# A change to a kernel

A Trainium2 kernel in raw Bass. Each change is traced through the code before it is run; then its result is given, and at the end why.

## The inputs

From the reference program:

~~~python
kernel_name = 'mk_seq_postln_d1_jaxref_r8_310f0e'
~~~

The reference program's inputs, by name, type and shape:

~~~text
L0_attn_x: float32 [16, 512, 128]
L0_attn_Wq: float32 [128, 128]
L0_attn_Wk: float32 [128, 128]
L0_attn_Wv: float32 [128, 128]
L0_attn_Wo: float32 [128, 128]
L0_attn_G1: float32 [128, 8]
L0_attn_G2: float32 [8, 128]
L0_attn_gamma: float32 [128]
L0_attn_beta: float32 [128]
L0_attn_theta: float32 [16, 1, 8]
L0_ffn_router_w: float32 [8, 128]
L0_ffn_rg: float32 [8, 128, 512]
L0_ffn_ru: float32 [8, 128, 512]
L0_ffn_rd: float32 [8, 512, 128]
L0_ffn_sg: float32 [128, 1024]
L0_ffn_su: float32 [128, 1024]
L0_ffn_sd: float32 [1024, 128]
~~~

## The kernel

This version passes the check below. Parts that the changes do not touch are left out, as marked.

~~~python
import concourse.bass as bass
from concourse import mybir
from contextlib import ExitStack
f32 = mybir.dt.float32
f32r = mybir.dt.float32r
bf16 = mybir.dt.bfloat16
i32 = mybir.dt.int32
u32 = mybir.dt.uint32
ALU = mybir.AluOpType
ACT = mybir.ActivationFunctionType
AX = mybir.AxisListType
P = 128
D = 128
B, S = 16, 512
NC = S // P
T = 64
NS = S // T - 1
H, HD = 16, 8
# ... lines 19 to 25 left out
LATE = 3
NB = 6
DIRECT = 10
EARLY = B - LATE
GROUPS = [(0, 4), (4, 4), (8, 2)]
# ... lines 31 to 36 left out
def build(nc, x, wqk, wvg, g1t, g2, wo, gamma, beta, theta, rwt, rg, ru, rd, sg, su, sd, out):
# ... lines 38 to 40 left out
    with ctx:
        def sb(name, shape, dt=f32):
            return ctx.enter_context(nc.sbuf_tensor(name, shape, dt))
        def sem(name):
            return ctx.enter_context(nc.semaphore(name))
        xg_d = nc.dram_tensor("dispatched_rows", [SLOTS, RW], f32, kind="Internal").ap()
        sum_d = nc.dram_tensor("summed_rows", [NT, D], f32, kind="Internal").ap()
        sum_b = sum_d.rearrange("(b p c) d -> b p (c d)", b=B, p=P)
        x1_d = nc.dram_tensor("x1_rows", [LATE, P, NC * D], f32, kind="Internal").ap()
        ident = sb("ident", [P, P])
        causal = sb("causal", [P, T])
# ... lines 52 to 58 stand in the diff
        minus_half = sb("minus_half", [P, 8])
        gam = sb("gam", [P, D])
        bet = sb("bet", [P, D])
        empty = sb("empty", [P, CT * RW])
        zeros = sb("zeros", [P, D])
        theta_s = sb("theta_s", [P, 2])
        phase = sb("phase", [P, 1])
        COARSE, FINE = S // 32, 32
        PARTS = 2 * (COARSE + FINE)
        table = sb("table", [P, 2, S])
# ... lines 69 to 74 left out
        wqk_hi, wqk_lo = we_hi[:, 1, 0], we_lo[:, 1, 0]
# ... lines 76 to 79 left out
        xhi = xgT_hi[:, 1, 0:2 * S].rearrange("p (i n) -> p i n", i=2)
        xlo = xgT_lo[:, 1, 0:2 * S].rearrange("p (i n) -> p i n", i=2)
        sq = sb("sq", [P, 2, S])
        QT = sb("QT", [P, 2, 2, 2, 2 * P])
        KT = sb("KT", [P, 2, 2, S])
# ... lines 85 to 141 left out
        wraw = flat(QT).rearrange("p (e g n) -> p e g n", e=2, g=2)
        wd = flat(KT)[:, 0:2 * FR].rearrange("p (e f d) -> p e f d", e=2, f=FR // P)
# ... lines 144 to 160 left out
        EG2 = ctx.enter_context(nc.psum_tensor("energy_and_gate_banks", [P, 2, 512], f32))
        banks = [ctx.enter_context(nc.psum_tensor(f"bank{i}", [P, 512], f32)) for i in range(4)]
        PB, OB, SBK, GB, UB = banks[0:2], EG2[:, 0], banks[2], EG2[:, 1], banks[3]
        AV2 = EB2[:, :, 4 * T:8 * T]
# ... lines 165 to 170 stand in the diff
        pe_kt = sem("k_by_token")
        pe_E = sem("energies")
        pe_S = sem("state_summed")
        pe_av = sem("attention_out")
# ... lines 175 to 184 left out
        a_xhi = sem("xhi_ready"); a_silu = sem("silu_ready"); a_v = sem("v_ready"); a_th = sem("gate_ready")
        a_kt = sem("kt_ready"); a_out = sem("out_copied"); a_x1T = sem("x1T_ready"); a_tw = sem("route_tanh")
        v_xlo = sem("xlo_ready"); v_qk = sem("qk_turned"); v_mask = sem("energies_masked"); v_S = sem("state_masked")
        v_y = sem("gated"); v_bn = sem("stats"); v_ag = sem("moments"); v_lm = sem("means_negated"); v_ve = sem("variance_eps"); v_ln = sem("ln_steps")
# ... lines 189 to 194 left out
        g_q0 = (sem("first_q_by_head_first"), sem("first_q_by_head_second")); g_qm = (sem("q_by_head_first"), sem("q_by_head_second"))
# ... lines 196 to 206 left out
        def need(eng, s, value):
            if value > 0:
                eng.wait_ge(s, value)
        def last(n):
            return min(n, B - 1)
        def within(b, lo, hi):
            return lo <= b <= hi
# ... lines 214 to 224 left out
        def loads_of_q(b):
            return P * b + P // 2 if b >= 0 else 0
        def q_by_head(eng, par, g2, h, loaded):
            rows = slice(16 * h, 16 * h + 16)
            eng.dma_start(QM[rows, g2, h % 2].rearrange("p t c n -> p (t c n)"),
                          QT[rows, par, g2].rearrange("p t n -> p (t n)")).then_inc(loaded, 16)
        products = KT[:, 0].rearrange("p i (a b) -> p i a b", b=FINE)
# ... lines 232 to 237 left out
        def gates_before(b, c):
# ... lines 239 to 243 left out
            return 8 * SPARE + spare_turn(b, 0) + ((0, 0, 1, 2) if b == DIRECT + 2 else (1, 2, 2, 2) if b == B - 1 else (1, 1, 2, 2))[c]
        def masks_before_spare(b, k):
            if b == DIRECT + 2:
                return 8 * b + (3, 5)[k]
            return 8 * b + ((-1, 1) if b == B - 1 else (-1, 3))[k]
        def normed_by_act(b):
# ... lines 250 to 255 stand in the diff
            return (UB if n == 1 else PB[0])[:]
        def position_bank(b):
            if no_ffn(b):
                return (UB[:] if b < B - 1 else PB[1])[:, 0:8 * NC]
# ... lines 260 to 268 left out
        SPARE, RELOADED, AGAIN = DIRECT, DIRECT + 1, DIRECT + 2
        def rows_stored(b):
            return sum(16 if k < DIRECT + 4 else 32 for k in range(DIRECT + 2, b + 1) if k != B)
        EARLY_SUMS = [m for m in range(B) if m not in [late(i) for i in range(LATE)]]
        JOBS = [[(m, False) for m in EARLY_SUMS[0:3]]]
        for g in range(1, LATE):
            JOBS.append([(late(g - 1), True)] + [(m, False) for m in EARLY_SUMS[5 * g - 2:5 * g + 3]])
        JOBS.append([(late(LATE - 1), True)])
        FIRST_JOB = [sum(len(x) for x in JOBS[:g]) for g in range(LATE + 1)]
        ALL_JOBS = [j for x in JOBS for j in x]
# ... lines 279 to 285 stand in the diff
                sp.dma_start(dst, src).then_inc(ld_g, 16)
            for dst, src in [(bet[:], beta.rearrange("(o d) -> o d", o=1).broadcast_to([P, D])), (wo_s[:], wo), (rwt_s[:], rwt),
                             (gam[:], gamma.rearrange("(o d) -> o d", o=1).broadcast_to([P, D]))]:
                sp.dma_start(dst, src).then_inc(ld_w, 16)
            sp.wait_ge(ld_x, 16)
# ... lines 291 to 294 left out
            sp.wait_ge(c_pool, 1)
# ... lines 296 to 303 left out
            def step(b, par):
                if within(b, 0, 13):
# ... lines 306 to 309 left out
                if no_ffn(b) or b == B + 1:
                    need(sp, v_x1, 4 * (b - 1))
                    sp.dma_start(sum_b[b - 2].rearrange("p (c d) -> p c d", c=NC), x1[:, par, :, 0:D]).then_inc(sp_x1b, 16)
                    if b < DIRECT + 4:
                        sp.wait_ge(sp_x1b, rows_stored(b))
                        sp.dma_start(x1t[:, par].rearrange("p c d -> p (c d)"), sum_b[b - 2]).then_inc(m_x1[par], 16)
                    else:
# ... lines 317 to 329 stand in the diff
                    need(sp, v_qk, 4 * b + 6)
                    for g2 in (0, 1):
                        need(sp, pe_E, 8 * b + 4 * g2 + 4)
                        for h in range(4 if b == -1 else 8):
                            q_by_head(sp, 1 - par, g2, h, g_qm[g2])
                if b == B:
                    sp.wait_ge(pe_av, 4 * B)
                    sp.dma_start(sd_s, sd.rearrange("(f p) d -> p f d", p=P)).then_inc(sd_ld, 16)
                    load_weights(0, 0)
                    keep_sum(SPARE, DIRECT)
                if b == B + 1:
                    keep_sum(RELOADED, DIRECT + 1)
# ... lines 342 to 348 left out
            def step(e, par):
                if within(e, 0, E - 2):
# ... lines 351 to 389 left out
        def _(gp):
            g = nc.gpsimd
            g.memset(ident[:], 0.0).then_inc(c_id, 1)
            gp.wait_ge(c_id, 1)
            g.affine_select(out=ident[:], in_=ident[:], compare_op=ALU.not_equal, fill=1.0, base=0,
                            pattern=[[-1, P]], channel_multiplier=1).then_inc(c_id, 1)
# ... lines 396 to 408 stand in the diff
            g.memset(headmask[:], 1.0).then_inc(c_pool, 1)
            g.memset(minus_half[:], -0.5).then_inc(c_pool, 1)
            g.memset(seen[:], 0.0).then_inc(c_pool, 1)
            g.iota(iota8[:], [[0, 2 * NC], [1, 8]], base=0, channel_multiplier=0,
                   allow_small_or_imprecise_dtypes=True).then_inc(c_pool, 1)
            g.iota(eoff[:], [[0, NC], [CAP, 8]], base=0, channel_multiplier=0,
                   allow_small_or_imprecise_dtypes=True).then_inc(c_pool, 1)
            for n, rows in ((13, slice(0, T)), (14, slice(T, P))):
                gp.wait_ge(c_pool, n)
                g.affine_select(out=causal[rows], in_=causal[rows], compare_op=ALU.is_ge, fill=0.0, base=0,
                                pattern=[[1, T]], channel_multiplier=-1).then_inc(c_pool, 1)
            gp.wait_ge(c_pool, 15)
            g.affine_select(out=before_f, in_=before_f, compare_op=ALU.is_gt, fill=0.0, base=0,
                            pattern=[[1, P]], channel_multiplier=-1).then_inc(c_pool, 1)
            for n, rows in ((16, slice(0, T)), (17, slice(T, P))):
                hm = headmask[rows].rearrange("p t (h j) -> p t h j", h=4)
                gp.wait_ge(c_pool, n)
                g.affine_select(out=hm, in_=hm, compare_op=ALU.is_ge, fill=0.0, base=0,
                                pattern=[[0, 2], [-16, 4], [0, 8]], channel_multiplier=1).then_inc(c_pool, 1)
            for n, rows in ((18, slice(0, T)), (19, slice(T, P))):
                hm = headmask[rows].rearrange("p t (h j) -> p t h j", h=4)
                gp.wait_ge(c_pool, n)
                g.affine_select(out=hm, in_=hm, compare_op=ALU.is_ge, fill=0.0, base=15,
                                pattern=[[0, 2], [16, 4], [0, 8]], channel_multiplier=-1).then_inc(c_pool, 1)
            gp.wait_ge(c_pool, 20)
            g.iota(x1[:, 0, :, D], [[1, NC]], base=-2 * S, channel_multiplier=NC,
                   allow_small_or_imprecise_dtypes=True).then_inc(c_pool, 1)
            g.iota(x1[:, 1, :, D], [[1, NC]], base=-S, channel_multiplier=NC,
                   allow_small_or_imprecise_dtypes=True).then_inc(c_pool, 1)
# ... lines 438 to 444 stand in the diff
            gp.wait_ge(a_wvg, 1)
            g.tensor_tensor(wvg_lo, wvg_s, wvg_hi.bitcast(f32), ALU.subtract).then_inc(v_wvg, 1)
            gp.wait_ge(z_qm, 1)
            gp.wait_ge(v_qk, 2)
            for g2 in (0, 1):
                for h in range(4, 8):
                    q_by_head(gp, 0, g2, h, g_q0[g2])
            xg_r = xg_d.rearrange("(e p j) d -> e p (j d)", e=E, p=P)
            gp.wait_ge(ld_w, 4 * 16)
            def step(b, par):
                f = b + 1
                def first_rstd(n):
                    need(gp, v_ve, 2 * n - 1)
                    g.tensor_tensor(rs[:], ve[:], minus_half[:, 0:NC], ALU.pow).then_inc(g_r1, 1)
                    if normed_by_act(n):
                        need(gp, g_r1, n)
                        g.tensor_tensor(centred1[:], less_mean[:], rs[:], ALU.mult).then_inc(g_c1, 1)
                def split_shared(i):
# ... lines 463 to 465 left out
                    g.tensor_tensor(lo, sraw[i], hi.bitcast(f32), ALU.subtract).then_inc(s_w, 1)
# ... lines 467 to 483 left out
                def fill(e):
                    gp.dma_start(xg_r[e], empty[:]).then_inc(g_fill, 16)
                if b in (1, 2):
                    gp.wait_ge(c_pool, 25)
                    gp.wait_ge(g_qm[1], loads_of_q(b))
# ... lines 489 to 567 left out
                if within(b, 1, B):
# ... lines 569 to 571 left out
                    if normed_by_act(b):
                        need(gp, g_r2, b)
                        g.tensor_tensor(centred2[:], less_mean2[:], rr[:, 1 - par, 0], ALU.mult).then_inc(g_c2, 1)
# ... lines 575 to 585 left out
            def split(k, kp):
                for i in (0, 1):
# ... lines 588 to 590 left out
                    g.tensor_tensor(we_lo[:, kp, i], wraw[:, kp, i], we_hi[:, kp, i].bitcast(f32),
                                    ALU.subtract).then_inc(e_w, 1)
# ... lines 593 to 607 left out
            def group(g):
                for n in range(FIRST_JOB[g], FIRST_JOB[g] + len(JOBS[g])):
# ... lines 610 to 614 left out
                    nc.gpsimd.tensor_tensor(shift[:, i], minus_mean[:, i], rs3[:, i], ALU.mult).then_inc(m_s, 1)
            stage3(gp, group)
        @block.scalar
        def _(act):
            a = nc.scalar
            act.wait_ge(c_pool, 1)
            a.activation(warm[:], zeros[:, 0:1], ACT.Silu).then_inc(c_warm, 1)
            def clear(t, count):
# ... lines 623 to 632 stand in the diff
            def copy_out(b, c, par):
                need(act, pe_av, 4 * b + c + 1)
                need(act, pe_wo, b - 1)
                a.activation(oT[:, par, P * c:P * (c + 1)].rearrange("p (s n) -> p s n", s=2), AV2[:, :, T * c:T * (c + 1)],
                             ACT.Copy).then_inc(a_out, 1)
            def values(f, par, i):
                need(act, pe_vg, 2 * f + i + 1)
                need(act, pe_av, 4 * (f - 1))
                for c in (0, 1):
                    src = PB[i][:, 256 * c:256 * c + D].rearrange("p (j i d) -> p j i d", j=4, i=4)
                    a.activation(vp_view(par, 2 * i + c), src, ACT.Copy).then_inc(a_v, 1)
                need(act, v_y, f - 1)
                src = PB[i][:].rearrange("p (c n) -> p c n", c=2)[:, :, D:2 * D]
                dst = th[:, par].rearrange("p (c n) -> p c n", c=NC)[:, 2 * i:2 * i + 2]
                a.activation(dst, src, ACT.Tanh, scale=0.5).then_inc(a_th, 1)
            def shared_silu(b, f, q=None):
                q = shared_turn(b) if q is None else q
                if q is not None:
# ... lines 651 to 653 left out
                    a.activation(sf[:, n % SF], GB[:], ACT.Silu).then_inc(a_sf, 1)
            def hidden_hi(b, f, q=None):
                q = shared_turn(b) if q is None else q
                if q is not None:
# ... lines 658 to 661 left out
                    a.activation(hs_hi[:, f], sf[:, n % SF], ACT.Copy).then_inc(a_hh, 1)
            def copy_down(q):
                need(act, pe_dn, q + 1)
                need(act, pe_dT, q)
                a.activation(down_T(q), UB[:], ACT.Copy).then_inc(a_dT, 1)
# ... lines 667 to 678 left out
            def step(b, par):
                f, fp = b + 1, 1 - par
                front, core = within(b, -1, 14), within(b, 0, B - 1)
                def input_hi(n=f):
                    need(act, pe_xT, n + 1)
                    need(act, pe_vg, 2 * n)
                    a.activation(xhi[:, 0], input_bank(n), ACT.Copy).then_inc(a_xhi, 1)
                def rows_turned():
                    need(act, pe_x1T, b - 1)
                    a.activation(x1T[:], PB[1][:], ACT.Copy).then_inc(a_x1T, 1)
                def rows_hi():
                    need(act, a_x1T, b - 1)
                    a.activation(xhi[:, 1], x1T[:], ACT.Copy).then_inc(a_x1h, 1)
                def keys_by_token():
                    for i in (0, 1):
                        need(act, pe_kt, 2 * f + i + 1)
                        need(act, pe_S, NS * (f - 1))
                        a.activation(Kt[:, fp, 2 * i:2 * i + 2], PB[i][:].rearrange("p (c n) -> p c n", c=2),
                                     ACT.Copy).then_inc(a_kt, 1)
                def opening():
# ... lines 699 to 704 left out
                    a.activation(wvg_s[:, D:2 * D], PB[1][:, 0:D], ACT.Copy).then_inc(a_g, 1)
                    act.wait_ge(a_g, 1)
                    a.activation(wvg_hi, wvg_s, ACT.Copy).then_inc(a_wvg, 1)
# ... lines 708 to 714 left out
                def first_blocks():
# ... lines 716 to 730 left out
                    if b == 0:
                        act.wait_ge(c_pool, 25)
                        a.activation(before[:], before_f, ACT.Copy).then_inc(a_bf, 1)
# ... lines 734 to 738 left out
                def with_feed_forward():
# ... lines 740 to 742 left out
                    if b > 2:
# ... lines 744 to 749 left out
                        silu(f, fp, 0)
                    else:
                        silu(f, fp, 0)
# ... lines 753 to 756 left out
                    silu(f, fp, 1)
                    hidden_hi(b, 0)
                    shared_silu(b, 1)
                    second_choice(b, par)
# ... lines 761 to 771 stand in the diff
                    hidden_hi(b, 4)
                    copy_out(b, 2, par)
                    shared_silu(b, 5)
                    values(f, fp, 1)
                    hidden_hi(b, 5)
# ... lines 777 to 781 left out
                def with_spare_pairs():
                    s0, s1 = spare_turn(b, 0), spare_turn(b, 1)
                    if b == DIRECT + 2:
# ... lines 785 to 792 left out
                    silu(f, fp, 0)
                    if b == DIRECT + 2:
# ... lines 795 to 854 left out
            def spread_silu(r, f):
# ... lines 856 to 860 left out
                a.activation(sf[:, f % 2], (GB[:], EB2[:, 0])[f % 2], ACT.Silu).then_inc(a_sf, 1)
# ... lines 862 to 865 left out
            a.activation(xhi[:, 1], OB[:], ACT.Copy).then_inc(a_x1h, 1)
# ... lines 867 to 869 left out
            a.activation(x1T[:], PB[1][:], ACT.Copy).then_inc(a_x1T, 1)
# ... lines 871 to 877 left out
            a.activation(xhi[:, 1], OB[:], ACT.Copy).then_inc(a_x1h, 1)
            act.wait_ge(pe_x1T, B)
            a.activation(x1T[:], PB[1][:], ACT.Copy).then_inc(a_x1T, 1)
# ... lines 881 to 883 left out
            def split_late(r, n):
                need(act, m_x1T, n)
                a.activation(x1T[:], PB[1][:], ACT.Copy).then_inc(m_a, 1)
                need(act, m_a, n)
                need(act, pe_up, 8 * r)
                a.activation(xhi[:, 1], x1T[:], ACT.Copy).then_inc(a_x1h, 1)
            def step(e, par):
                def split(k, kp, groups):
                    for i in groups:
# ... lines 893 to 896 left out
                        a.activation(xgT_hi[:, kp, P * t0:P * (t0 + n)], PB[(3 * kp + i) % 2][:, 0:P * n],
                                     ACT.Copy).then_inc(e_hi, 1)
                def group(n):
                    for f in range(4):
# ... lines 901 to 904 left out
                        a.activation(sq[:, f % 2, 0:w], EB[f % 2][:, 0:w], ACT.Silu).then_inc(e_silu, 1)
# ... lines 906 to 919 left out
            def group(g):
# ... lines 921 to 927 left out
                def shared_silu(f):
                    need(act, pe_gt, 8 * r + f + 1)
                    need(act, v_h, 8 * r + f - 1)
                    a.activation(sf[:, f % 2], (GB[:], EB2[:, 0])[f % 2], ACT.Silu).then_inc(a_sf, 1)
# ... lines 932 to 943 left out
                if within(g, 0, LATE - 2):
# ... lines 945 to 949 left out
        def _(dve):
# ... lines 951 to 956 left out
                dve.wait_ge(c_dve, n_c[0])
            dve.wait_ge(c_pool, 5)
            link(v.tensor_reduce(cosine[:], bits[:], AX.X, ALU.add))
            link(v.tensor_scalar(phase[:], cosine[:], 0.25, None, ALU.mult))
# ... lines 961 to 967 stand in the diff
                link(v.tensor_scalar(angle[:, 2 * COARSE + FINE * i:2 * COARSE + FINE * (i + 1)], pos_n, theta_s[:, i:i + 1], None,
                                     ALU.mult))
            angles = angle[:].unsqueeze(1).broadcast_to([P, 2, PARTS])
            link(v.scalar_tensor_tensor(turns[:], angles, 0.15915494309189535, shift_by[:], ALU.mult, ALU.add))
            link(v.tensor_scalar(turns[:], turns[:], MAGIC, None, ALU.add))
            link(v.tensor_scalar(turns[:], turns[:], MAGIC, None, ALU.subtract))
            for k, part in enumerate(TWO_PI):
                link(v.scalar_tensor_tensor(sines[:], turns[:], -part, angles if k == 0 else sines[:], ALU.mult, ALU.add))
            link(v.scalar_tensor_tensor(sines[:], shift_by[:], 6.283185307179586, sines[:], ALU.mult, ALU.add))
            v.tensor_scalar(sines[:], sines[:], PI_IN, -PI_IN, ALU.min, ALU.max).then_inc(v_ang, 1)
            dve.wait_ge(a_xhi, 1)
            v.tensor_tensor(xlo[:, 0], PB[0][:], xhi[:, 0].bitcast(f32), ALU.subtract).then_inc(v_xlo, 1)
            dve.wait_ge(c_sin, 1)
            by_place = table[:].rearrange("p i (a b) -> p i a b", b=FINE)
            def table_product(i):
                link(v.tensor_tensor(by_place[:, i], coarse[0][:, i], fine[1][:, i], ALU.mult))
            def table_sum(i):
                link(v.tensor_tensor(products[:, i], coarse[1][:, i], fine[0][:, i], ALU.mult))
                link(v.tensor_tensor(table[:, i], table[:, i], KT[:, 0, i], ALU.add))
            def turn(f, fp, i):
                dst = QT[:, fp, :, i] if i < 2 else KT[:, fp, i % 2]
                need(dve, a_silu, 4 * f + i + 1)
                need(dve, pe_av, 4 * (f - 1))
                if i < 2:
                    need(dve, g_qm[1], loads_of_q(f - 2))
                    if f == 2:
                        need(dve, g_q0[1], P // 2)
                activated, angles = sq[:, i % 2], table[:, i % 2]
                if i < 2:
                    activated, angles = (z.rearrange("p (g n) -> p g n", g=2) for z in (activated, angles))
                v.tensor_tensor(dst, activated, angles, ALU.mult).then_inc(v_qk, 1)
            def mask(b, par, c):
                if within(b, 0, B - 1):
                    need(dve, pe_av, 4 * b + c - 1)
                    for i in (0, 1):
                        need(dve, pe_E, 8 * b + 2 * c + i + 1)
                        v.tensor_tensor(EM[:, c % 2, i].rearrange("p (r h) n -> p r h n", r=2),
                                        (EG2, EB2)[i][:, :, 0:4 * T].rearrange("p r (h n) -> p r h n", h=4),
                                        causal[:].unsqueeze(1).unsqueeze(1).broadcast_to([P, 2, 4, T]), ALU.mult).then_inc(v_mask, 1)
            def mask_state(b, k):
                if within(b, 0, B - 1) and k < NS:
                    need(dve, pe_S, NS * b + k + 1)
                    need(dve, pe_av, 4 * (b - 1) + (k + 1) // 2 + 1)
                    v.tensor_tensor(SM[:, k, 0:64], SBK[:, 0:64], headmask[:].rearrange("p t n -> p (t n)"),
                                    ALU.mult).then_inc(v_S, 1)
            def shared_add(q, rows, bank=UB):
# ... lines 1014 to 1020 left out
                v.tensor_tensor(xs[:, q % 2], rows, bank[:].rearrange("p (c d) -> p c d", c=NC), ALU.add).then_inc(v_xs, 1)
            def shared_hidden(b, f, q=None):
                q = shared_turn(b) if q is None else q
                if q is not None:
# ... lines 1025 to 1027 left out
                    v.tensor_tensor(sf[:, n % SF], sf[:, n % SF], UB[:], ALU.mult).then_inc(v_h, 1)
            def hidden_lo(b, f, q=None):
                q = shared_turn(b) if q is None else q
                if q is not None:
                    n = 8 * q + f
                    need(dve, a_hh, n + 1)
                    v.tensor_tensor(hs_lo[f], sf[:, n % SF], hs_hi[:, f].bitcast(f32), ALU.subtract).then_inc(v_hl, 1)
            def moments(src, dst, n, s_bn, s_ag):
# ... lines 1036 to 1038 left out
                for c in range(NC):
                    v.bn_aggr(dst[:, c], st[:, c]).then_inc(s_ag, 1)
                need(dve, s_ag, 4 * n + 4)
            def scale_x1(b, buf):
# ... lines 1043 to 1045 left out
                for c in range(0 if normed_by_act(b) else NC):
                    v.tensor_scalar(x1[:, buf, c, 0:D], s1[:, c], mv2[:, c, 0:1], rr[:, buf, 0, c:c + 1],
                                    ALU.subtract, ALU.mult).then_inc(v_x1, 1)
                v.tensor_scalar(x1[:, buf, :, D], x1[:, buf, :, D], 2.0 * S, None, ALU.add).then_inc(v_tok, 1)
            def gate_norm(b):
# ... lines 1051 to 1053 left out
                v.scalar_tensor_tensor(y2[:].rearrange("p c d -> p (c d)"), th[:, (b - 1) % 2], 1.0, PB[0][:], ALU.add,
                                       ALU.mult).then_inc(v_y, 1)
            def gate_moments(b):
                need(dve, v_y, b)
                moments(y2, mv, 2 * (b - 1), v_bn, v_ag)
                if normed_by_act(b):
                    v.tensor_scalar(less_mean[:], mv[:, :, 0], -1.0, None, ALU.mult).then_inc(v_lm, 1)
                v.tensor_scalar(ve[:], mv[:, :, 1], 4 * EPS, None, ALU.add).then_inc(v_ve, 1)
            def centre(b):
                if normed_by_act(b):
                    need(dve, a_nm, 4 * normed_before(b + 1))
                    v.tensor_tensor(wv[:], wv[:], gam[:].unsqueeze(1).broadcast_to([P, NC, D]), ALU.mult).then_inc(v_ln, 4)
                    return
                for c in range(NC):
                    v.scalar_tensor_tensor(wv[:, c], y2[:, c], mv[:, c, 0:1], gam[:], ALU.subtract,
                                           ALU.mult).then_inc(v_ln, 1)
# ... lines 1070 to 1080 left out
            def second_moments(b):
                need(dve, v_ln, 8 * b)
                moments(s1, mv2, 2 * (b - 1) + 1, v_bn, v_ag)
                if normed_by_act(b):
                    v.tensor_scalar(less_mean2[:], mv2[:, :, 0], -1.0, None, ALU.mult).then_inc(v_lm, 1)
                v.tensor_scalar(vq[:, 0], mv2[:, :, 1], EPS, None, ALU.add).then_inc(v_M2, 1)
            def mean_square(b):
# ... lines 1088 to 1090 left out
                v.tensor_tensor(vq[:, 1], vq[:, 1], mv2[:, :, 1], ALU.mult).then_inc(v_M2, 1)
                need(dve, v_M2, 3 * (b - 1) + 3)
                v.tensor_scalar(vq[:, 1], vq[:, 1], EPS_RMS, None, ALU.add).then_inc(v_ve, 1)
            def copy_logits(b):
                need(dve, pe_lg, b - 1)
                v.tensor_copy(lg[:].rearrange("p c e -> p (c e)"), PB[1][:, 0:8 * NC]).then_inc(v_lg, 1)
# ... lines 1097 to 1104 left out
            def choices(b, par):
                R = 9 * (b - 2)
                v.tensor_tensor(gap[:], m8[:, :, 0], m8[:, :, 1], ALU.subtract).then_inc(v_rt, 1)
                need(dve, v_rt, R + 9)
                v.tensor_tensor(gapr[:], gap[:], rr[:, par, 1], ALU.mult).then_inc(v_gap, 1)
# ... lines 1110 to 1115 left out
            def read_positions(b):
                need(dve, pe_pos, b - 1)
                posb = position_bank(b).rearrange("p (c e) -> p c e", c=NC)
                v.tensor_scalar(over[:], posb, float(CAP), FAR, ALU.is_ge, ALU.mult).then_inc(v_P, 1)
                v.tensor_tensor(slotv[:], posb, eoff[:], ALU.add).then_inc(v_pos, 1)
            def slots(b, par):
# ... lines 1122 to 1128 left out
                for k in (0, 1):
                    v.tensor_tensor(pick[:, NC * k:NC * (k + 1)], oh[:, NC * k:NC * (k + 1)], slotv[:],
                                    ALU.mult).then_inc(v_M, 1)
# ... lines 1132 to 1135 left out
            def step(b, par):
# ... lines 1137 to 1139 left out
                def input_lo(n=f):
                    need(dve, a_xhi, n + 1)
                    need(dve, pe_vg, 2 * n)
                    v.tensor_tensor(xlo[:, 0], input_bank(n), xhi[:, 0].bitcast(f32), ALU.subtract).then_inc(v_xlo, 1)
                def rows_of_block_lo():
                    need(dve, a_x1h, b - 1)
                    v.tensor_tensor(xlo[:, 1], x1T[:], xhi[:, 1].bitcast(f32), ALU.subtract).then_inc(v_x1l, 1)
# ... lines 1147 to 1184 left out
                def with_feed_forward():
# ... lines 1186 to 1196 left out
                    mask_state(b, 1)
                    if shared_turn(b - 1) is not None:
                        slots(b - 1, 1 - par)
                    rows_of_block_lo()
# ... lines 1201 to 1207 stand in the diff
                    shared_hidden(b, 0)
                    mask(b, par, 1)
# ... lines 1210 to 1215 stand in the diff
                    turn(f, fp, 1)
                    shared_hidden(b, 2)
                    mask(b, par, 2)
                    mask_state(b, 5)
                    hidden_lo(b, 1)
                    shared_hidden(b, 3)
                    turn(f, fp, 2)
                    hidden_lo(b, 2)
                    shared_hidden(b, 4)
                    turn(f, fp, 3)
# ... lines 1226 to 1348 left out
            def spread_hidden(r, f):
# ... lines 1350 to 1354 left out
                v.tensor_tensor(hs[:, f], sf[:, f % 2], (UB[:], EB2[:, 1])[f % 2], ALU.mult).then_inc(v_h, 1)
            def rows_lo(r):
                need(dve, a_x1h, r + 1)
                v.tensor_tensor(xlo[:, 1], OB[:], xhi[:, 1].bitcast(f32), ALU.subtract).then_inc(v_x1l, 1)
# ... lines 1359 to 1392 left out
            def split_late(n, r):
                need(dve, a_x1h, r + 1)
                v.tensor_tensor(xlo[:, 1], x1T[:], xhi[:, 1].bitcast(f32), ALU.subtract).then_inc(v_x1l, 1)
            def step(e, par):
                def goals(k, kp):
                    need(dve, e_ldx, 16 * (k + 1))
                    v.tensor_scalar(second[:], xg[:, kp, :, D + 1], expert[:, 0:1], 2.0, ALU.is_equal,
                                    ALU.mult).then_inc(e_ix, 1)
                    need(dve, e_ix, 4 * k + 1)
                    v.scalar_tensor_tensor(second[:], second[:], 1.0, xg[:, kp, :, D + 2], ALU.subtract,
                                           ALU.mult).then_inc(e_ix, 1)
                    v.tensor_scalar(expert[:], expert[:], 1.0, None, ALU.add).then_inc(e_ix, 1)
                    need(dve, e_ix, 4 * k + 3)
                    v.tensor_scalar(share[:, kp], second[:], 0.5, 0.5, ALU.mult, ALU.add).then_inc(e_ix, 1)
# ... lines 1407 to 1409 left out
                def split(k, kp, groups):
                    for i in groups:
# ... lines 1412 to 1415 left out
                        cols = slice(P * t0, P * (t0 + n))
                        v.tensor_tensor(xgT_lo[:, kp, cols], PB[(3 * kp + i) % 2][:, 0:P * n],
                                        xgT_hi[:, kp, cols].bitcast(f32), ALU.subtract).then_inc(e_lo, 1)
                def group(n):
                    hp = (n + par) % 2
                    for f in range(4):
# ... lines 1422 to 1427 left out
                        v.tensor_tensor(he[:, hp, f, 0:w], sq[:, f % 2, 0:w], EB[2 + f % 2][:, 0:w],
                                        ALU.mult).then_inc(e_h, 1)
                def rows(n):
# ... lines 1431 to 1434 left out
                    v.tensor_tensor(ye[:, par, t0:t0 + cnt], (OB, SBK)[(n + par) % 2][:, 0:P * cnt].rearrange("p (t d) -> p t d", t=cnt),
                                    share[:, par, t0:t0 + cnt].unsqueeze(2).broadcast_to([P, cnt, D]), ALU.mult).then_inc(e_y, 1)
# ... lines 1437 to 1453 left out
            def group(g):
# ... lines 1455 to 1467 left out
                def moments_of(n):
# ... lines 1469 to 1471 left out
                    v.tensor_scalar(minus_mean[:, i], mv3[:, i, :, 0], -1.0, None, ALU.mult).then_inc(m_ve, 1)
                    v.tensor_scalar(ve[:], mv3[:, i, :, 1], EPS, None, ALU.add).then_inc(m_ve, 1)
                def hidden(f):
# ... lines 1475 to 1479 left out
                    v.tensor_tensor(hs[:, f], sf[:, f % 2], (UB[:], EB2[:, 1])[f % 2], ALU.mult).then_inc(v_h, 1)
# ... lines 1481 to 1485 left out
                def last_sum(n, half):
# ... lines 1487 to 1494 left out
                    bank = (UB, GB)[half][:, 256 * half:256 * half + 256].rearrange("p (c d) -> p c d", c=2)
                    v.tensor_tensor(ac[:, i, cs], ac[:, i, cs], bank, ALU.add).then_inc(m_sum, 1)
# ... lines 1497 to 1502 left out
                def last_rows(n):
                    i = n % NB
                    need(dve, m_s, n + 1)
                    for c in (2, 3):
                        v.tensor_scalar(ac[:, i, c], ac[:, i, c], rs3[:, i, c:c + 1], shift[:, i, c:c + 1],
                                        ALU.mult, ALU.add).then_inc(m_o2, 1)
# ... lines 1509 to 1517 left out
                for f in range(8):
# ... lines 1519 to 1524 left out
                    if within(g, 1, LATE - 1) and f in (2, 5):
                        stats(n + 1 + f // 5)
                    if within(g, 1, LATE - 1) and f in (3, 6):
                        spread(n + 1 + f // 6)
                if within(g, 0, LATE - 2):
# ... lines 1530 to 1535 left out
        def _(pe):
            t = nc.tensor
            pe.wait_ge(c_id, 2)
            def three(dst, w_hi, w_lo, x_hi, x_lo):
                t.matmul(dst, w_hi, x_hi, start=True, stop=False)
                t.matmul(dst, w_hi, x_lo, start=False, stop=False)
# ... lines 1542 to 1547 stand in the diff
                    if f == 1:
                        need(pe, a_kt, 1)
                elif i == 1:
                    if f - 1 > DIRECT + 2:
                        need(pe, a_kt, 2 * f)
                    elif shared_turn(f - 1) is not None:
                        need(pe, v_lg, f - 2)
                    else:
                        need(pe, a_x1T, f - 2)
                    if f == 0:
                        pe.wait_ge(a_g, 1)
                elif i == 2:
                    need(pe, a_silu, 4 * f + 1)
                    need(pe, v_y, f - 1)
                else:
# ... lines 1563 to 1568 stand in the diff
                    need(pe, v_hl, 8 * q + f + 1)
                    if f == 0:
                        need(pe, v_h, 8 * (q + 1))
                    t.matmul(UB[:], sd_hi[:, f], hs_hi[:, f], start=(f == 0), stop=False)
                    t.matmul(UB[:], sd_hi[:, f], hs_lo[f], start=False, stop=False)
# ... lines 1574 to 1576 left out
            def down_back(q, bank):
                need(pe, a_dT, q + 1)
                for c in range(NC):
                    ins = t.transpose(bank[:, P * c:P * (c + 1)], down_T(q)[:, P * c:P * (c + 1)], ident[:])
                ins.then_inc(pe_dT, 1)
            def from_states(b, par, c):
# ... lines 1583 to 1585 left out
                cols = slice(T * c, T * (c + 1))
                for crossed in (1, 0):
                    for s in (0, 1):
                        k, j = 2 * c + s, (s + crossed) % 2
                        rows = slice(T * j, T * j + T)
# ... lines 1591 to 1598 left out
            def attend(b, par, c):
                need(pe, pe_sm, 4 * b + c + 1)
                cols = slice(T * c, T * (c + 1))
# ... lines 1602 to 1609 left out
                ins.then_inc(pe_av, 1)
            def step(b, par):
# ... lines 1612 to 1614 left out
                def energies(c):
# ... lines 1616 to 1624 left out
                    for t2 in (0, 1):
                        for s in (0, 1):
                            tok = slice(T * s, T * (s + 1))
                            for r in range(4):
                                rows = slice(32 * r, 32 * r + 32)
# ... lines 1630 to 1632 left out
                                if t2 == 1 and s == 1 and r % 2 == 1:
                                    ins.then_inc(pe_E, 1)
# ... lines 1635 to 1652 left out
                def shared_gate(f, q=None):
# ... lines 1654 to 1665 left out
                    three(GB[:], ws_hi[:, 0, ff], ws_lo[:, 0, ff], xhi[:, 1], xlo[:, 1]).then_inc(pe_gt, 1)
                def shared_up(f, q=None):
# ... lines 1668 to 1675 left out
                    three(UB[:], ws_hi[:, 1, ff], ws_lo[:, 1, ff], xhi[:, 1], xlo[:, 1]).then_inc(pe_up, 1)
# ... lines 1677 to 1696 left out
                def input_turned(n=f):
                    need(pe, ld_x, 16 * (n + 1))
                    if n > 1:
                        need(pe, a_kt, 2 * n - 1)
                    for c in range(NC):
# ... lines 1702 to 1708 stand in the diff
                        tok = slice(P * (2 * i + c), P * (2 * i + c + 1))
                        ins = three_r(PB[i][:, 256 * c:256 * c + 256], tok)
                    ins.then_inc(pe_vg, 1)
                def keys_turned():
                    need(pe, v_qk, 4 * f + 4)
                    for i in (0, 1):
                        need(pe, a_v, 4 * f + 2 * i + 2)
                        need(pe, a_th, 2 * f + i + 1)
                        for c in (0, 1):
                            for half in (0, 1):
                                ins = t.transpose(PB[i][:, 256 * c + P * half:256 * c + P * half + P],
                                                  KT[:, fp, half, P * (2 * i + c):P * (2 * i + c + 1)], ident[:])
                        ins.then_inc(pe_kt, 1)
                def opening():
                    input_turned()
                    pe.wait_ge(ld_g, 3 * 16)
                    t.matmul(PB[1][:, 0:D], g1t_s, g2_s, start=True, stop=True).then_inc(c_g, 1)
                    pe.wait_ge(a_wq, 1)
                    pe.wait_ge(v_wq, 1)
                    for i in range(4):
                        project(f, i)
                    values_projected(0)
                    values_projected(1)
# ... lines 1732 to 1756 left out
                def with_feed_forward():
                    if b == 2:
                        input_turned()
                        states_and_out(0)
                        project(f, 0)
# ... lines 1762 to 1764 left out
                    else:
# ... lines 1766 to 1771 left out
                        project(f, 0)
# ... lines 1773 to 1775 left out
                    project(f, 1)
                    shared_up(0)
                    energies_and_state(1)
                    project_out(b)
# ... lines 1780 to 1791 stand in the diff
                    values_projected(1)
                    shared_up(5)
                    energies_and_state(3)
                    keys_turned()
                    positions(b)
                    shared_pair(6)
                    shared_pair(7)
                def with_spare_pairs():
                    s0, s1 = spare_turn(b, 0), spare_turn(b, 1)
                    if b == DIRECT + 2:
# ... lines 1802 to 1811 left out
                    project(f, 0)
                    if b == DIRECT + 2:
# ... lines 1814 to 1929 left out
            def spread_pair(r, f):
# ... lines 1931 to 1938 left out
                three((GB[:], EB2[:, 0])[f % 2], ws_hi[:, 0, ff], ws_lo[:, 0, ff], xhi[:, 1], xlo[:, 1]).then_inc(pe_gt, 1)
# ... lines 1940 to 1945 left out
                three((UB[:], EB2[:, 1])[f % 2], ws_hi[:, 1, ff], ws_lo[:, 1, ff], xhi[:, 1], xlo[:, 1]).then_inc(pe_up, 1)
# ... lines 1947 to 1995 left out
            def step(e, par):
                def turn_rows(k, kp, groups):
                    need(pe, e_ldx, 16 * (k + 1))
                    for i in groups:
                        t0, n = GROUPS[i]
                        bank = (3 * kp + i) % 2
# ... lines 2002 to 2005 left out
                def gate_up(n):
                    cols = slice(P * GROUPS[n][0], P * (GROUPS[n][0] + GROUPS[n][1]))
# ... lines 2008 to 2011 left out
                    for f in range(4):
                        need(pe, e_h, 12 * e + 4 * n + f - 1)
                        ff = slice(P * f, P * (f + 1))
                        for gu in (0, 1):
                            if e == 0 and n == 0 and f == 1 and gu == 1:
                                pe.wait_ge(v_xs, EARLY)
                            three(EB[2 * gu + f % 2][:, 0:w], we_hi[:, par, gu, ff], we_lo[:, par, gu, ff],
                                  xgT_hi[:, par, cols], xgT_lo[:, par, cols]).then_inc((e_gt, e_gu)[gu], 1)
# ... lines 2020 to 2047 left out
            def group(g):
# ... lines 2049 to 2053 left out
                for f in range(8):
# ... lines 2055 to 2057 left out
                    three((GB[:], EB2[:, 0])[f % 2], ws_hi[:, 0, ff], ws_lo[:, 0, ff], xhi[:, 1], xlo[:, 1]).then_inc(pe_gt, 1)
# ... lines 2059 to 2061 left out
                    three((UB[:], EB2[:, 1])[f % 2], ws_hi[:, 1, ff], ws_lo[:, 1, ff], xhi[:, 1], xlo[:, 1]).then_inc(pe_up, 1)
# ... lines 2063 to 2065 left out
                for c in range(NC):
                    bank = GB if g == LATE - 1 and c > 1 else UB
# ... lines 2068 to 2076 left out
def kernel(**inputs):
# ... lines 2078 to 2086 left out
    theta = _np.broadcast_to(d["theta"].reshape(2, H // 2, 1, HD), (2, H // 2, 2, HD)).reshape(2, P).T
# ... lines 2088 to 2099 left out
~~~

## The check

Each version is built for the chip and then run in the instruction-level simulator with its race detector on. The run must end, and the outputs must be finite and agree with the reference within bounds. A version can fail by a data race, a semaphore race, a deadlock, NaN or inf, wrong values, a read of memory that it has not written, or a refusal by the build. The simulator fills memory that was never written with NaN and refuses most reads of bytes that still belong to an earlier tile.

## Change 1, to the kernel above

~~~diff
--- before.py
+++ after.py
@@ -52,7 +52,7 @@
         before = sb("before", [P, P], bf16)
         ones = sb("ones", [P, P], bf16)
         headmask = sb("headmask", [P, 2, 32])
-        bits = sb("bits", [P, 8])
+        bits = sb("bits", [P, P // 2])
         cosine = sb("cosine", [P, 1])
         iota8 = sb("iota8", [P, 2 * NC, 8])
         eoff = sb("eoff", [P, NC, 8])
@@ -165,6 +165,7 @@
         EB = [EB2[:, 0], EB2[:, 1], GB, UB]
         ld_w = sem("weights_loaded"); ld_q = sem("wqk_loaded"); ld_g = sem("wv_g1_g2_loaded"); ld_t = sem("theta_loaded"); z_vp = sem("values_cleared"); z_qm = sem("q_by_head_cleared"); ld_x = sem("x_loaded"); c_pool = sem("pool_constants"); c_id = sem("identity")
         c_dve = sem("dve_constants"); c_sin = sem("table_ready"); c_g = sem("g1g2_product"); a_wq = sem("wqk_hi_ready"); v_wq = sem("wqk_lo_ready"); v_ang = sem("angles_ready"); a_g = sem("g1g2_copied"); a_wvg = sem("wvg_hi_ready"); v_wvg = sem("wvg_lo_ready"); a_bf = sem("before_ready"); c_warm = sem("act_table_warm")
+        once_ld = (sem("queries_doubled"), sem("keys_doubled"))
         pe_xT = sem("x_transposed")
         pe_qk = sem("qk_projected")
         pe_vg = sem("vg_projected")
@@ -250,6 +251,10 @@
             return shared_turn(b) is not None
         def normed_before(b):
             return min(max(b - 2, 0), DIRECT)
+        def by_copy(w):
+            return w.rearrange("p (h d t) -> p h t d", t=2, d=HD)
+        def projected_once(f):
+            return within(f, 3, DIRECT + 2)
         def no_ffn(b):
             return DIRECT + 2 <= b < B
         def input_bank(n):
@@ -279,7 +284,9 @@
         block = ctx.enter_context(nc.Block())
         @block.sync
         def _(sp):
-            sp.dma_start(theta_s[:], theta).then_inc(ld_t, 16)
+            theta_v = theta.rearrange("(h t d) i -> t h d i", t=2, d=HD)
+            sp.dma_start(theta_s[0::2], theta_v[0]).then_inc(ld_t, 16)
+            sp.dma_start(theta_s[1::2], theta_v[1]).then_inc(ld_t, 16)
             sp.dma_start(xin[:, 0], x_v[0]).then_inc(ld_x, 16)
             sp.dma_start(sq[:, 0], wqk).then_inc(ld_q, 16)
             for dst, src in [(g1t_s, g1t), (g2_s, g2), (wvg_s[:, 0:D], wvg)]:
@@ -317,13 +324,31 @@
                         n = [late(i) for i in range(LATE)].index(b - 2)
                         sp.dma_start(x1_d[n].rearrange("p (c d) -> p c d", c=NC), x1[:, par, :, 0:D]).then_inc(sp_x1b, 16)
                         sp.wait_ge(sp_x1b, rows_stored(b))
+                def double(f, fp, i):
+                    need(sp, a_silu, 4 * f + 2 * i + 2)
+                    need(sp, pe_av, 4 * (f - 1))
+                    need(sp, pe_E, 8 * (f - 1))
+                    need(sp, pe_kt, 2 * (f - 2) + 2)
+                    need(sp, g_qm[0], loads_of_q(f - 2))
+                    need(sp, g_qm[1], loads_of_q(f - 2))
+                    for g2 in (0, 1):
+                        rows = sq[P // 2 * g2:P // 2 * (g2 + 1), i]
+                        for t2 in (0, 1):
+                            if i == 0:
+                                sp.dma_start(QT[t2::2, fp, :, g2], rows.rearrange("p (t n) -> p t n", t=2)).then_inc(once_ld[0], 16)
+                            else:
+                                sp.dma_start(KT[t2::2, fp, g2], rows).then_inc(once_ld[1], 16)
                 def keep_sum(q, m):
                     need(sp, v_xs, q + 1)
                     sp.dma_start(sum_b[m], xs[:, q % 2].rearrange("p c d -> p (c d)")).then_inc(sp_x1, 16)
                     need(sp, sp_x1, 16 * (q + 1))
                     sp.sem_inc(xs_free, 1)
+                if projected_once(b + 1):
+                    double(b + 1, 1 - par, 0)
                 if shared_turn(b - 1) is not None:
                     keep_sum(shared_turn(b - 1), shared_turn(b - 1))
+                if projected_once(b + 1):
+                    double(b + 1, 1 - par, 1)
                 if within(b, -1, 14):
                     if b == -1:
                         sp.wait_ge(z_qm, 1)
@@ -396,13 +421,11 @@
             g.memset(zeros[:], 0.0).then_inc(c_pool, 1)
             g.iota(pos_n, [[1, FINE]], base=0, channel_multiplier=0,
                    allow_small_or_imprecise_dtypes=True).then_inc(c_pool, 1)
-            g.memset(bits[:], 1.0).then_inc(c_pool, 1)
+            g.memset(bits[:], 0.0).then_inc(c_pool, 1)
             gp.wait_ge(c_pool, 3)
-            g.affine_select(out=bits[:], in_=bits[:], compare_op=ALU.is_ge, fill=0.0, base=0,
-                            pattern=[[-16, 8]], channel_multiplier=1).then_inc(c_pool, 1)
-            gp.wait_ge(c_pool, 4)
-            g.affine_select(out=bits[:], in_=bits[:], compare_op=ALU.is_ge, fill=0.0, base=7,
-                            pattern=[[16, 8]], channel_multiplier=-1).then_inc(c_pool, 1)
+            for n in (0, P // 4):
+                g.affine_select(out=bits[:, n:n + P // 4], in_=bits[:, n:n + P // 4], compare_op=ALU.not_equal, fill=1.0, base=-2 * n,
+                                pattern=[[-2, P // 4]], channel_multiplier=1).then_inc(c_pool, 1)
             g.memset(causal[:], 1.0).then_inc(c_pool, 1)
             g.memset(before_f, 1.0).then_inc(c_pool, 1)
             g.memset(ones[:], 1.0).then_inc(c_pool, 1)
@@ -438,7 +461,8 @@
             g.memset(expert[:], 0.0).then_inc(c_pool, 1)
             gp.wait_ge(ld_q, 16)
             gp.wait_ge(a_wq, 1)
-            g.tensor_tensor(wqk_lo, sq[:, 0], wqk_hi.bitcast(f32), ALU.subtract).then_inc(v_wq, 1)
+            raw_by_copy = sq[:, 0].rearrange("p (h t d) -> p h t d", t=2, d=HD)
+            g.tensor_tensor(by_copy(wqk_lo), raw_by_copy, by_copy(wqk_hi.bitcast(f32)), ALU.subtract).then_inc(v_wq, 1)
             g.memset(empty[:], 0.0).then_inc(c_pool, 1)
             gp.wait_ge(c_pool, 24)
             g.memset(empty[:].rearrange("p (j w) -> p j w", w=RW)[:, :, D:D + 1], NOWHERE).then_inc(c_pool, 1)
@@ -623,10 +647,19 @@
                 return a.activation(t.rearrange("p (a n) -> p a n", n=P), zeros[:].unsqueeze(1).broadcast_to([P, count // P, P]), ACT.Copy)
             clear(VP[:, 0].rearrange("p c n -> p (c n)"), 4 * 512).then_inc(z_vp, 1)
             act.wait_ge(ld_q, 16)
-            a.activation(wqk_hi, sq[:, 0], ACT.Copy).then_inc(a_wq, 1)
+            hi_by_copy, raw_by_copy = by_copy(wqk_hi), sq[:, 0].rearrange("p (h t d) -> p h t d", t=2, d=HD)
+            a.activation(hi_by_copy, raw_by_copy, ACT.Copy).then_inc(a_wq, 1)
             def silu(f, par, i):
+                if projected_once(f):
+                    need(act, pe_qk, 4 * f + 2 * i + 2)
+                    need(act, v_qk, 4 * f)
+                    need(act, once_ld[i], 64 * (f - 3))
+                    a.activation(sq[:, i], PB[i][:], ACT.Silu).then_inc(a_silu, 2)
+                    return
                 need(act, pe_qk, 4 * f + i + 1)
                 need(act, v_qk, 4 * f + i - 1)
+                if f == DIRECT + 3:
+                    need(act, once_ld[i % 2], 64 * DIRECT)
                 if f == 0 and i == 0:
                     act.wait_ge(v_wq, 1)
                 a.activation(sq[:, i % 2], PB[i % 2][:], ACT.Silu).then_inc(a_silu, 1)
@@ -761,11 +794,9 @@
                     hidden_hi(b, 1)
                     copy_out(b, 1, par)
                     shared_silu(b, 2)
-                    silu(f, fp, 2)
+                    values(f, fp, 0)
                     hidden_hi(b, 2)
-                    silu(f, fp, 3)
                     shared_silu(b, 3)
-                    values(f, fp, 0)
                     shared_silu(b, 4)
                     hidden_hi(b, 3)
                     normed(b)
@@ -961,7 +992,7 @@
             for i in (0, 1):
                 link(v.memset(shift_by[:, i], 0.25 * i))
             link(v.tensor_scalar(shift_by[:, :, 0:2 * COARSE], shift_by[:, :, 0:2 * COARSE], phase[:, 0:1], None, ALU.add))
-            dve.wait_ge(ld_t, 16)
+            dve.wait_ge(ld_t, 32)
             for i in (0, 1):
                 link(v.tensor_scalar(angle[:, COARSE * i:COARSE * (i + 1)], pos_n[:, 0:COARSE], theta_s[:, i:i + 1], float(FINE),
                                      ALU.mult, ALU.mult))
@@ -1201,7 +1232,6 @@
                     mask_state(b, 2)
                     if shared_turn(b - 1) is not None:
                         shared_add(b - 3, x1[:, 1 - par, :, 0:D])
-                    turn(f, fp, 0)
                     copy_logits(b)
                     two_best(b)
                     choices(b, par)
@@ -1210,6 +1240,7 @@
                     mask_state(b, 3)
                     hidden_lo(b, 0)
                     gate_norm(b)
+                    turn(f, fp, 0)
                     shared_hidden(b, 1)
                     mask_state(b, 4)
                     gate_moments(b)
@@ -1542,6 +1573,7 @@
                 return t.matmul(dst, w_lo, x_hi, start=False, stop=True)
             def project(f, i):
                 bank = i % 2
+                once = projected_once(f)
                 if i == 0:
                     need(pe, a_xhi, f + 1)
                     need(pe, v_xlo, f + 1)
@@ -1563,6 +1595,10 @@
                     need(pe, a_silu, 4 * f + 2)
                     need(pe, v_lg, f - 2)
                 cols = slice(P * i, P * (i + 1))
+                if once:
+                    cols = slice(2 * P * i, 2 * P * (i + 1), 2)
+                    three(PB[bank][:], wqk_hi[:, cols], wqk_lo[:, cols], xhi[:, 0], xlo[:, 0]).then_inc(pe_qk, 2)
+                    return
                 three(PB[bank][:], wqk_hi[:, cols], wqk_lo[:, cols], xhi[:, 0], xlo[:, 0]).then_inc(pe_qk, 1)
             def down_by_column(q, parts):
                 for f in parts:
@@ -1702,7 +1738,9 @@
                         ins = t.transpose(input_bank(n)[:, P * c:P * (c + 1)], xin[:, n % 2, c], ident[:])
                     ins.then_inc(pe_xT, 1)
                 def values_projected(i):
-                    need(pe, a_silu, 4 * f + 3 + i)
+                    need(pe, a_silu, 4 * f + 4 if projected_once(f) else 4 * f + 3 + i)
+                    if projected_once(f):
+                        need(pe, v_y, f - 1)
                     if f == 0:
                         pe.wait_ge(v_wvg, 1)
                     for c in (0, 1):
@@ -1780,12 +1818,10 @@
                     shared_pair(1)
                     states_and_out(2)
                     shared_gate(2)
-                    project(f, 2)
+                    values_projected(0)
                     shared_up(2)
                     energies_and_state(2)
-                    project(f, 3)
                     shared_pair(3)
-                    values_projected(0)
                     shared_pair(4)
                     states_and_out(3)
                     shared_gate(5)
~~~

### Trace

1. The hunks in order.
 - `bits` grows from [P, 8] to [P, 64].
 - Semaphores `once_ld[0..1]` are added.
 - `by_copy` and `projected_once` (f in 3..12) are added.
 - `theta` arrives by two DMAs into even and odd partitions of `theta_s`, on `ld_t`.
 - SP gains `double`, four DMAs per i from `sq[:, i]` into `QT` (i=0) or `KT` (i=1), counted on `once_ld[i]`.
 - Pool builds `bits` differently, on `c_pool`.
 - `wqk_hi` and `wqk_lo` are written in permuted column order.
 - `silu` gets a branch with `a_silu` += 2; in ACT's step, `silu(f, fp, 2)` and `silu(f, fp, 3)` go and `values(f, fp, 0)` moves up.
 - DVE waits `ld_t` 32; `turn(f, fp, 0)` moves after `gate_norm(b)`.
 - `project` gets a branch with step-2 columns and `pe_qk` += 2.
 - `values_projected` waits `a_silu` 4f+4 and `v_y` f-1.
 - PE's step drops `project(f, 2)` and `project(f, 3)` and moves `values_projected(0)` up.

2. `bits`. The first select keeps elements where p - 2k is not 0 and fills 1.0 where it is, for k = 0..31. The second has base -64 and covers p = 64, 66, ..., 126. A row sum is therefore 1 for even p and 0 for odd p. Formerly the sum was 1 for the first eight of each sixteen partitions, which is copy t=0. With the new order 16h + 2d + t, even p is t=0, so the phase agrees. Is the `c_pool` count kept? One memset and two selects replace one memset and two selects, so `gp.wait_ge(c_pool, 3)` and `dve.wait_ge(c_pool, 5)` still match. The two selects touch disjoint columns. Growth is 224 bytes per partition.

3. `theta`. `theta_v[t]` has shape [8, 8, 2] and the destination `theta_s[t::2]` has [64, 2]; both hold 128 elements in the order h, d, i, and row 2(8h+d)+t gets theta of (h, d). Each DMA adds 16, and `dve.wait_ge(ld_t, 32)` demands both. Whether the builder matches differing dim splits is not settled by the printed lines; element counts agree.

4. Weights. `by_copy(w)` views columns (h d t) as h, t, d, matching raw (h t d). ACT writes `hi_by_copy` over 512 columns, and Pool writes `by_copy(wqk_lo)` after `gp.wait_ge(a_wq, 1)`. All 512 columns are written under both names before PE's `pe.wait_ge(a_wq, 1)` and `v_wq` waits. The operands are SBUF with dim 0 as partition, legal for both engines. For f=0..2 `project` uses 128 contiguous columns as before, so each output partition is 16h+2d+t, matching step 2. The 16-row head grouping remains.

5. `project` for f=3. With i=0, `cols = slice(0, 256, 2)`: the 128 t=0 columns, all 16 heads by 8 dims. PB[0] therefore holds the compact Q for both head groups: partitions 0..63 group 0, 64..127 group 1. With i=1 the columns are 256..510 step 2, compact K in PB[1]. `pe_qk` becomes 14, then 16, and ACT's `need(act, pe_qk, 4 * f + 2 * i + 2)` asks for 14 and 16. These counts match.

6. `silu` for f=3. ACT waits `v_qk` 12, which three blocks of four turns supply, and `once_ld[i]` >= 0, skipped. It writes `sq[:, 0]` and sets `a_silu` to 14; the second call writes `sq[:, 1]` and sets 16. For f=12 the wait is `once_ld[i]` >= 576, nine blocks of 64. For f=13, `64 * DIRECT` is 640, ten blocks, f=3..12. The counts match.

7. `double` for f=3 on SP. It waits `a_silu` 14 (i=0), `pe_av` 8, `pe_E` 16, `pe_kt` 4 and `g_qm` counts of 192. Then `sp.dma_start(QT[t2::2, fp, :, g2], rows...)` sends compact row (h d) to partition 2(h d)+t2, shapes [64, 2, 256] on both sides. Four DMAs add 64 to `once_ld[0]`. The mapping is sensible: QT then holds doubled but unrotated activations. Something must next multiply them by `table`.

8. Which instruction does that, and does it wait for the DMAs? The only printed producer of `v_qk` is `turn`. Its body lies between the DVE hunk at old line 961 (new 992) and the one at old line 1201 (new 1232); both offsets are 31, so no line was added there, and no hunk touches it. It remains:
 - `dst = QT[:, fp, :, i] if i < 2 else KT[:, fp, i % 2]`
 - `need(dve, a_silu, 4 * f + i + 1)` and `need(dve, pe_av, 4 * (f - 1))`
 - `activated, angles = sq[:, i % 2], table[:, i % 2]`
 - `v.tensor_tensor(dst, activated, angles, ALU.mult).then_inc(v_qk, 1)`
 Nothing in it names `once_ld`. Both printed waits on `once_ld` belong to ACT's `silu`, for the reuse of `sq`.

9. The f=3 trip at b=2. `turn(3, fp, 0)` waits `a_silu` 13 and `pe_av` 8, plus `g_qm[1]` for loads of block f-2. The first `silu` raises `a_silu` by 2 to 14, which releases both this `turn` and SP's `double(3, fp, 0)`. DVE writes `QT[:, fp, :, 0]` on all partitions; SP's DMAs with g2=0 write `QT[0::2, fp, :, 0]` and `QT[1::2, fp, :, 0]`, the same bytes. Could another path order them? SP's waits in `double` include no `v_qk`, and DVE's moved position after `gate_norm(b)` puts no wait for these DMAs ahead of it. The DMA completion reaches DVE only via `once_ld`, which DVE does not wait on, and ACT's next `once_ld` wait is at f=4, after `v_qk` 16. Issuing a DMA is not its completion: the Trainium skill's DMA page says the landed data is known only by the full semaphore increment. The write-write pair is unordered on every schedule.

10. The read of `sq[:, 1]`. `turn(3, fp, 1)` waits `a_silu` 14, met by `silu` i=0 alone, yet reads `sq[:, 1]`, which `silu` i=1 writes before raising `a_silu` to 16. No printed wait in `turn` closes it, but `hidden_lo(b, 0)`, ahead of this turn on DVE, waits `a_hh`, which ACT raises in `hidden_hi(b, 0)` after `silu(f, fp, 1)`. The K turns i=2 and 3 write `KT[:, fp, 0]` and `KT[:, fp, 1]`, and `double` i=1 writes the same bytes, again unordered. Had no race been reported, the values would also be wrong: `turn` multiplies the compact `sq[:, 0]`, holding Q only, by table 0, and uses `sq[:, 0]` again for K.

11. Is there a stop before that? `turn` 0..3 ask `a_silu` 13, 14, 15, 16, all met by the two increments of 2. `values_projected(0)` asks `a_silu` 16 and `v_y` 2. ACT reaches the second `silu` before `values(f, fp, 0)`, and DVE reaches `gate_norm(b)` before `turn(f, fp, 0)`, so `v_y` does not hang on the new turn position. SP asks `v_qk` 4b+6 = 14 only after both `double` calls, and DVE does not wait for SP's doubled rows. No cycle appears in the printed lines; some waits of `project_out` and `gate_norm` are left out.

12. Weighing. Set-up and blocks f=0..2 keep consistent counts. At f=3, the unchanged `turn` and the new `double` DMAs write the same `QT` bytes with no wait between them, and `KT` follows. This is met first and on every schedule; wrong values would come behind it. A build refusal over the theta DMA's dim split is a smaller possibility. The forecast is a data race.

Verdict before the run: it fails with a data race (chance of passing: 3 in 100).

### Result

The version failed with a data race.

~~~text
RaceCondition: Single-core race (core 0)
WRITE(QT) without proper synchronization with prior op WRITE(QT) that updates queries_doubled to 16, but this WRITE only waited on queries_doubled >= 0. The prior op is SDMA packets on HWDGE queue of SP (qSPDynamicHW) engines 0,1,2,3,4,5,6,7,8,9,10,11,12,13,14,15 (#58 on engine 0).
Prior Instruction I-136 :  SP DMACopy wait:S[q_by_head_second]>=192 out=[dt.float32@QT_set+1024:[[4096, 64], [512, 2], [1, 256]]] in=[dt.float32@sq_set:[[1024, 64], [256, 2], [1, 256]]] queue=qSPDynamicHW mode=Copy oob_is_err=True cce_op=AluOpType.bypass single_packet=False ant_dge_precooked=False  update:S[queries_doubled]+=16
Current Instruction I-4709 : DVE TensorTensor wait:S[q_by_head_second]>=192 out=[dt.float32@QT_set+1024:[[2048, 128], [512, 2], [1, 256]]] in=[dt.float32@sq_set:[[1024, 128], [1, 512]], dt.float32@table_set:[[1024, 128], [1, 512]]] op=AluOpType.mult  update:S[qk_turned]++1
~~~

## Trying a fix

Steps 8 to 10 found this: SP's DMACopy I-136, raising `queries_doubled` by 16, and DVE's I-4709 are step 9's two `QT` writes. The repair belongs in `turn`: await all four doubling copies, then multiply `dst` in place; `once_ld[1]` mends `KT` likewise.

~~~diff
--- before.py
+++ after.py
@@ -1027,4 +1027,7 @@
                 if i < 2:
                     activated, angles = (z.rearrange("p (g n) -> p g n", g=2) for z in (activated, angles))
+                if projected_once(f):
+                    need(dve, once_ld[i // 2], 64 * (f - 2))
+                    activated = dst
                 v.tensor_tensor(dst, activated, angles, ALU.mult).then_inc(v_qk, 1)
             def mask(b, par, c):
~~~

Blocks 3 to 12 give 64 to 640 on each `once_ld`, so `64 * (f - 2)` covers exactly the block's four copies. The next block's increments follow `silu`'s wait on `v_qk`, hence these waits. `dst` already has the shape of `angles`. SP needs no turn of block f before either `double`, so no cycle shows. The remaining risk is a second fault in the reordered banks or in left-out waits, hidden until now; a pass is likelier than not. Chance of passing: 77 in 100.

The patched version passed the check.

The run confirms that the `once_ld` wait and the in-place multiply remove the race and give right values, `KT` included; the patched version was not run on a chip. The patch cures the fault and keeps the doubling. The kept `a_silu` and `pe_av` waits are already implied by the doubling for blocks 3 to 12. The forecast's claim of no cycle rested partly on left-out lines; the run ended.

## Why change 1 failed

The deciding rule is in the Trainium skill's DMA page: data is known to have landed only once the full semaphore increment has arrived. Before the change no DMA doubled rows into `QT` or `KT`; `turn` wrote the rotated values itself, straight from `sq`. A chip would be harmed: either write may land last, and neither leaves the doubled, rotated rows. The chip case is not run.

The trace in hindsight. Steps 8 and 9 decided it, and both hold. The message names the pair of step 9, with the count on `q_by_head_second` that step 7 had worked out.

Step 10's further faults, the `KT` writes and the compact operand, are absent from the patched version, which waits on `once_ld` and reads `dst`. Its run also settles step 3's doubt about the theta split and, in the simulator, step 11's open waits. Step 11 rested partly on left-out waits and said so.

To carry over. When a change makes a DMA prepare a buffer that an existing compute instruction used to fill alone, check that this instruction is ordered after the DMA's full completion count, by its own wait or through another engine's, and that it takes the prepared buffer as its input.
